# Reordering of the next group's QKV projection between the probability transposes in the attention pipeline (TensorE and ScalarE group schedules)

A Trainium2 kernel in raw Bass, reviewed for correctness before it was run.

## The reference

~~~python
import numpy as np
import jax
import jax.numpy as jnp
def _softmax(x, axis=-1):
    return jax.nn.softmax(x, axis=axis)
def _gelu(x):
    return jax.nn.gelu(x, approximate=True)
def _silu(x):
    return jax.nn.silu(x)
def _sigmoid(x):
    return jax.nn.sigmoid(x)
def _layernorm(x, axis=-1, eps=1e-05):
    m = jnp.mean(x, axis=axis, keepdims=True)
    v = jnp.var(x, axis=axis, keepdims=True)
    return (x - m) / jnp.sqrt(v + eps)
def _scatter_add(tgt, idx, src, axis=0):
    return tgt.at[idx].add(src)
def _segment_sum(src, seg, n):
    return jax.ops.segment_sum(src, seg, n)
kernel_name = 'mk_seq_postln_d2_jaxref_r8_c0657c'
def setup_inputs(seed: int=0):
    np.random.seed(seed)
    _w = jnp.asarray
    def _L0_attn_setup():
        import jax, jax.numpy as jnp
        import numpy as np
        HQ, HK, DH = (32, 8, 64)
        ROPE_BASE = 10000.0
        def _rope_tables(T, dtype):
            pos = jnp.arange(T, dtype=jnp.float32)
            inv_freq = 1.0 / ROPE_BASE ** (jnp.arange(0, DH, 2, dtype=jnp.float32) / DH)
            freqs = pos[:, None] * inv_freq[None, :]
            cos = jnp.concatenate([jnp.cos(freqs), jnp.cos(freqs)], -1).astype(dtype)
            sin = jnp.concatenate([jnp.sin(freqs), jnp.sin(freqs)], -1).astype(dtype)
            return (cos, sin)
        def _rotate_half(t):
            return jnp.concatenate([-t[..., DH // 2:], t[..., :DH // 2]], -1)
        key = jax.random.key(seed)
        k1, k2, k3, k4 = jax.random.split(key, 4)
        B, T, D = (2, 256, 256)
        std = 0.02 / np.sqrt(24)
        kv_std = std / np.sqrt(HQ / HK)
        return {'x': jax.random.normal(k1, (B, T, D), jnp.float32), 'Wq': jax.random.normal(k2, (D, HQ * DH), jnp.float32) * std, 'Wkv': jax.random.normal(k3, (D, 2 * HK * DH), jnp.float32) * kv_std, 'Wo': jax.random.normal(k4, (HQ * DH, D), jnp.float32) * std}
    _L0_attn_in = _L0_attn_setup()
    def _L0_ffn_setup():
        import jax, jax.numpy as jnp
        import numpy as np
        HIDDEN = 256
        INTER = 1024
        SCALE = 64.0
        def fwht(x):
            orig_shape = x.shape
            n = orig_shape[-1]
            x = x.reshape(-1, n)
            h = 1
            while h < n:
                x = x.reshape(-1, n // (2 * h), 2, h)
                a, b = (x[:, :, 0, :], x[:, :, 1, :])
                x = jnp.stack([a + b, a - b], axis=2).reshape(-1, n)
                h *= 2
            return (x / jnp.sqrt(jnp.asarray(n, x.dtype))).reshape(orig_shape)
        key = jax.random.key(seed)
        ks = jax.random.split(key, 8)
        inp = jax.random.normal(ks[0], (4, 256, HIDDEN), dtype=jnp.float32)
        SU_ug = jnp.where(jax.random.bernoulli(ks[1], 0.5, (HIDDEN,)), 1.0, -1.0).astype(jnp.float32)
        SU_dp = jnp.where(jax.random.bernoulli(ks[2], 0.5, (INTER,)), 1.0, -1.0).astype(jnp.float32)
        Wscale_ug = jax.random.uniform(ks[3], (2 * INTER,), jnp.float32, 0.5, 1.5)
        Wscale_dp = jax.random.uniform(ks[4], (HIDDEN,), jnp.float32, 0.5, 1.5)
        W_up = jax.random.normal(ks[5], (INTER, HIDDEN), dtype=jnp.float32) * 0.02
        W_gate = jax.random.normal(ks[6], (INTER, HIDDEN), dtype=jnp.float32) * 0.02
        W_down = jax.random.normal(ks[7], (HIDDEN, INTER), dtype=jnp.float32) * 0.02
        return {'input': inp, 'SU_ug': SU_ug, 'SU_dp': SU_dp, 'Wscale_ug': Wscale_ug, 'Wscale_dp': Wscale_dp, 'W_up': W_up, 'W_gate': W_gate, 'W_down': W_down}
    _L0_ffn_in = _L0_ffn_setup()
    def _L1_attn_setup():
        import jax, jax.numpy as jnp
        import numpy as np
        N_HEAD = 16
        key = jax.random.key(seed)
        k1, k2, k3 = jax.random.split(key, 3)
        B, T, C = (2, 256, 256)
        x = jax.random.normal(k1, (B, T, C), dtype=jnp.float32)
        w_attn = jax.random.normal(k2, (C, 3 * C), dtype=jnp.float32) * (1.0 / np.sqrt(C))
        w_proj = jax.random.normal(k3, (C, C), dtype=jnp.float32) * (1.0 / np.sqrt(C))
        return {'x': x, 'w_attn': w_attn, 'w_proj': w_proj}
    _L1_attn_in = _L1_attn_setup()
    def _L1_ffn_setup():
        import jax, jax.numpy as jnp
        import numpy as np
        H = 256
        E = 8
        TOPK = 2
        I_MOE = 128
        I_SH = 512
        def _silu_and_mul(gu):
            g, u = jnp.split(gu, 2, axis=-1)
            return jax.nn.silu(g) * u
        key = jax.random.key(seed)
        ks = jax.random.split(key, 6)
        s = lambda *sh: 1.0 / np.sqrt(sh[-2])
        hidden_states = jax.random.normal(ks[0], (2, 128, H), dtype=jnp.float32)
        w_gate = jax.random.normal(ks[1], (H, E), dtype=jnp.float32) * (1.0 / np.sqrt(H))
        w_gate_up = jax.random.normal(ks[2], (E, H, 2 * I_MOE), dtype=jnp.float32) * (1.0 / np.sqrt(H))
        w_down = jax.random.normal(ks[3], (E, I_MOE, H), dtype=jnp.float32) * (1.0 / np.sqrt(I_MOE))
        w_sh_gate_up = jax.random.normal(ks[4], (H, 2 * I_SH), dtype=jnp.float32) * (1.0 / np.sqrt(H))
        w_sh_down = jax.random.normal(ks[5], (I_SH, H), dtype=jnp.float32) * (1.0 / np.sqrt(I_SH))
        return {'hidden_states': hidden_states, 'w_gate': w_gate, 'w_gate_up': w_gate_up, 'w_down': w_down, 'w_sh_gate_up': w_sh_gate_up, 'w_sh_down': w_sh_down}
    _L1_ffn_in = _L1_ffn_setup()
    _d = {'L0_attn_x': _L0_attn_in['x'], 'L0_attn_Wq': _L0_attn_in['Wq'], 'L0_attn_Wkv': _L0_attn_in['Wkv'], 'L0_attn_Wo': _L0_attn_in['Wo'], 'L0_ffn_SU_ug': _L0_ffn_in['SU_ug'], 'L0_ffn_SU_dp': _L0_ffn_in['SU_dp'], 'L0_ffn_Wscale_ug': _L0_ffn_in['Wscale_ug'], 'L0_ffn_Wscale_dp': _L0_ffn_in['Wscale_dp'], 'L0_ffn_W_up': _L0_ffn_in['W_up'], 'L0_ffn_W_gate': _L0_ffn_in['W_gate'], 'L0_ffn_W_down': _L0_ffn_in['W_down'], 'L1_attn_w_attn': _L1_attn_in['w_attn'], 'L1_attn_w_proj': _L1_attn_in['w_proj'], 'L1_ffn_w_gate': _L1_ffn_in['w_gate'], 'L1_ffn_w_gate_up': _L1_ffn_in['w_gate_up'], 'L1_ffn_w_down': _L1_ffn_in['w_down'], 'L1_ffn_w_sh_gate_up': _L1_ffn_in['w_sh_gate_up'], 'L1_ffn_w_sh_down': _L1_ffn_in['w_sh_down']}
    _x0 = _d['L0_attn_x']
    _d['L0_attn_x'] = jax.random.normal(jax.random.fold_in(jax.random.key(seed), 1), (4, 512, 256), dtype=_x0.dtype)
    del _x0
    return _d
def reference(L0_attn_x, L0_attn_Wq, L0_attn_Wkv, L0_attn_Wo, L0_ffn_SU_ug, L0_ffn_SU_dp, L0_ffn_Wscale_ug, L0_ffn_Wscale_dp, L0_ffn_W_up, L0_ffn_W_gate, L0_ffn_W_down, L1_attn_w_attn, L1_attn_w_proj, L1_ffn_w_gate, L1_ffn_w_gate_up, L1_ffn_w_down, L1_ffn_w_sh_gate_up, L1_ffn_w_sh_down):
    def _L0_attn_ref(x, Wq, Wkv, Wo):
        import jax, jax.numpy as jnp
        import numpy as np
        HQ, HK, DH = (32, 8, 64)
        ROPE_BASE = 10000.0
        def _rope_tables(T, dtype):
            pos = jnp.arange(T, dtype=jnp.float32)
            inv_freq = 1.0 / ROPE_BASE ** (jnp.arange(0, DH, 2, dtype=jnp.float32) / DH)
            freqs = pos[:, None] * inv_freq[None, :]
            cos = jnp.concatenate([jnp.cos(freqs), jnp.cos(freqs)], -1).astype(dtype)
            sin = jnp.concatenate([jnp.sin(freqs), jnp.sin(freqs)], -1).astype(dtype)
            return (cos, sin)
        def _rotate_half(t):
            return jnp.concatenate([-t[..., DH // 2:], t[..., :DH // 2]], -1)
        B, T, D = x.shape
        g = HQ // HK
        scale = DH ** (-0.5)
        q = (x @ Wq).reshape(B, T, HQ, DH).transpose(0, 2, 1, 3)
        kv = (x @ Wkv).reshape(B, T, 2, HK, DH)
        k = kv[:, :, 0].transpose(0, 2, 1, 3)
        v = kv[:, :, 1].transpose(0, 2, 1, 3)
        k = jnp.repeat(k, g, axis=1)
        v = jnp.repeat(v, g, axis=1)
        cos, sin = _rope_tables(T, x.dtype)
        q = q * cos + _rotate_half(q) * sin
        k = k * cos + _rotate_half(k) * sin
        scores = jnp.einsum('bhqd,bhkd->bhqk', q, k) * scale
        causal = jnp.triu(jnp.ones((T, T), bool), 1)
        scores = jnp.where(causal, -jnp.inf, scores)
        attn = jax.nn.softmax(scores.astype(jnp.float32), axis=-1).astype(x.dtype)
        out = jnp.einsum('bhqk,bhkd->bhqd', attn, v)
        out = out.transpose(0, 2, 1, 3).reshape(B, T, HQ * DH)
        return out @ Wo
    def _L0_ffn_ref(input, SU_ug, SU_dp, Wscale_ug, Wscale_dp, W_up, W_gate, W_down):
        import jax, jax.numpy as jnp
        import numpy as np
        HIDDEN = 256
        INTER = 1024
        SCALE = 64.0
        def fwht(x):
            orig_shape = x.shape
            n = orig_shape[-1]
            x = x.reshape(-1, n)
            h = 1
            while h < n:
                x = x.reshape(-1, n // (2 * h), 2, h)
                a, b = (x[:, :, 0, :], x[:, :, 1, :])
                x = jnp.stack([a + b, a - b], axis=2).reshape(-1, n)
                h *= 2
            return (x / jnp.sqrt(jnp.asarray(n, x.dtype))).reshape(orig_shape)
        n = SU_ug.shape[0]
        x = input.reshape(-1, n)
        x = fwht(x * SU_ug) / SCALE
        x_up = x @ W_up.T * (Wscale_ug[:INTER] * SCALE)
        x_gate = x @ W_gate.T * (Wscale_ug[INTER:] * SCALE)
        x = jax.nn.silu(x_gate) * x_up
        x = fwht(x * SU_dp) / SCALE
        x = x @ W_down.T * (Wscale_dp * SCALE)
        return x.reshape(input.shape)
    def _L1_attn_ref(x, w_attn, w_proj):
        import jax, jax.numpy as jnp
        import numpy as np
        N_HEAD = 16
        B, T, C = x.shape
        H = N_HEAD
        D = C // H
        qkv = x @ w_attn
        q, k, v = jnp.split(qkv, 3, axis=-1)
        q = q.reshape(B, T, H, D).transpose(0, 2, 1, 3)
        k = k.reshape(B, T, H, D).transpose(0, 2, 1, 3)
        v = v.reshape(B, T, H, D).transpose(0, 2, 1, 3)
        scale = 1.0 / np.sqrt(D).astype(np.float32)
        att = jnp.einsum('bhqd,bhkd->bhqk', q, k) * scale
        causal = jnp.tril(jnp.ones((T, T), dtype=bool))
        att = jnp.where(causal[None, None, :, :], att, jnp.float32(-jnp.inf))
        att = jax.nn.softmax(att, axis=-1)
        y = jnp.einsum('bhqk,bhkd->bhqd', att, v)
        y = y.transpose(0, 2, 1, 3).reshape(B, T, C)
        return y @ w_proj
    def _L1_ffn_ref(hidden_states, w_gate, w_gate_up, w_down, w_sh_gate_up, w_sh_down):
        import jax, jax.numpy as jnp
        import numpy as np
        H = 256
        E = 8
        TOPK = 2
        I_MOE = 128
        I_SH = 512
        def _silu_and_mul(gu):
            g, u = jnp.split(gu, 2, axis=-1)
            return jax.nn.silu(g) * u
        orig_shape = hidden_states.shape
        x = hidden_states.reshape(-1, orig_shape[-1])
        router_logits = x @ w_gate
        probs = jax.nn.softmax(router_logits, axis=-1)
        topk_w, topk_ids = jax.lax.top_k(probs, TOPK)
        topk_w = topk_w / jnp.sum(topk_w, axis=-1, keepdims=True)
        combine = jnp.sum(topk_w[..., None] * jax.nn.one_hot(topk_ids, E, dtype=x.dtype), axis=1)
        gu = jnp.einsum('th,ehf->etf', x, w_gate_up)
        act = _silu_and_mul(gu)
        eo = jnp.einsum('eti,eih->eth', act, w_down)
        routed = jnp.einsum('te,eth->th', combine, eo)
        shared = _silu_and_mul(x @ w_sh_gate_up) @ w_sh_down
        return (routed + shared).reshape(orig_shape)
    x = L0_attn_x
    x = _layernorm(x + _L0_attn_ref(x, L0_attn_Wq, L0_attn_Wkv, L0_attn_Wo), axis=-1)
    x = _layernorm(x + _L0_ffn_ref(x, L0_ffn_SU_ug, L0_ffn_SU_dp, L0_ffn_Wscale_ug, L0_ffn_Wscale_dp, L0_ffn_W_up, L0_ffn_W_gate, L0_ffn_W_down), axis=-1)
    x = _layernorm(x + _L1_attn_ref(x, L1_attn_w_attn, L1_attn_w_proj), axis=-1)
    x = _layernorm(x + _L1_ffn_ref(x, L1_ffn_w_gate, L1_ffn_w_gate_up, L1_ffn_w_down, L1_ffn_w_sh_gate_up, L1_ffn_w_sh_down), axis=-1)
    return x
_drawn_inputs = setup_inputs
def setup_inputs(seed=0):
    import zlib
    import numpy as np
    out = dict(_drawn_inputs(seed))
    spreads = {}
    factors = {'L0_attn_Wq': 23.949, 'L0_attn_Wkv': 7.524, 'L0_attn_Wo': 8.0}
    for name, (base, spread) in spreads.items():
        noise = np.random.default_rng([zlib.crc32(name.encode()), seed]).standard_normal(out[name].shape)
        drawn = base * np.exp(spread * noise) if base else spread * noise
        out[name] = jnp.asarray(drawn.astype(out[name].dtype))
    for name, factor in factors.items():
        out[name] = (out[name] * factor).astype(out[name].dtype)
    return out
~~~

## The kernel before

This version passed the check below.

Parts that the change does not touch are left out, as marked.

~~~python
from contextlib import ExitStack
import numpy as np
import concourse.bass as bass
from concourse import mybir
ALU = mybir.AluOpType
ACT = mybir.ActivationFunctionType
F32 = mybir.dt.float32
BF16 = mybir.dt.bfloat16
F32R = mybir.dt.float32r
U32 = mybir.dt.uint32
AX = mybir.AxisListType.X
P = 128
B, T, D = 4, 512, 256
TT = T // P
KC = D // P
HQ, HK, DH = 32, 8, 64
G0 = HK
H1, D1 = 16, 16
HEADS = 4
G1 = H1 // HEADS
INTER = 1024
MT = INTER // P
E, TOPK, I_MOE, I_SH = 8, 2, 128, 512
SH = I_SH // P
EPS = 1e-5
MASKED = -1e30
ROPE_BASE = 10000.0
PARTS = [(0, 0), (0, 1), (1, 0)]
SCORE_BANKS = [[(3, 0)], [(2, 0)], [(1, 0), (0, 256)]]
PROB_AT = [0, 128, 384, 768]
PROBS = 1280
STAT_AT = {3: 0, 2: 1, 1: 2, 0: 3}
NARROW = 256
TURN_BANKS = [[(0, 0)], [(1, 0), (3, 384)], [(2, 0)]]
TURN_WIDTH = [512, 512, 256]
TURN_AT = {0: 0, 1: 512, 3: 896, 2: 1024}
# ... lines 37 to 49 left out
FIRST = Attention("a0", G0, DH, True, True)
SECOND = Attention("a1", G1, D1, False, False)
def build(nc, x, Wq, Wkv, Wo, SU_ug, SU_dp, Ws_ug, Ws_dp, W_up, W_gate, W_down, w_attn, w_proj,
          w_router, w_gate_up, w_down, w_sh_gate_up, w_sh_down, c_ident, c_had, c_rope, c_mask, c_experts, c_rest, out):
    with ExitStack() as ctx:
        def sem(name):
            return ctx.enter_context(nc.semaphore(name))
        def sb(name, shape, dt=F32, at=ctx):
            return at.enter_context(nc.sbuf_tensor(name, shape, dt))
        bank = [ctx.enter_context(nc.psum_tensor(f"bank{i}", [P, 512], F32)) for i in range(8)]
# ... lines 60 to 129 left out
                @block.sync
                def _(sp):
                    sp.dma_start(ident[:], c_ident).then_inc(const_in, 16)
                    sp.dma_start(rest_rows[:], c_rest).then_inc(const_in, 16)
                    sp.dma_start(mask32[:], c_mask).then_inc(const_in, 16)
                    sp.dma_start(x_cur[:], x.rearrange("b (t p) d -> b p t d", p=P)[0]).then_inc(x_loaded, 16)
                @block.vector
                def _(dve):
                    dve.memset(half[:], -0.5)
                    dve.wait_ge(const_in, 16 * 3)
                    dve.tensor_copy(ident16[:], ident[:])
                    dve.tensor_copy(mask16[:], mask32[:])
        def attention(a, stage, load_weights, first_loads, loads, raw, out_weights, scale, fetch_more=None, split_more=None):
            with ExitStack() as st:
                def tmp(name, shape, dt=F32):
                    return sb(f"{a.name}_{name}", shape, dt, st)
                def asem(name):
                    return sem(f"{a.name}_{name}")
                GR, NPV = a.groups, a.pv_groups
                NT = 3 * HEADS
                QK = HEADS + a.kv_heads
                out_tiles = GR * NPV
                width = max(a.cols, NARROW)
                w_qkv = [tmp(f"w_qkv{n}", [P, KC, GR, width], F32R) for n in range(2)]
                w_out = tmp("w_out", [P, out_tiles, D]) if out_weights is None else out_weights
                if a.rope:
                    rope = tmp("rope", [P, 2, TT, DH])
                    q_cos = tmp("q_cos", [P, 2, a.qk_cols])
                    q_sin = tmp("q_sin", [P, 2, a.qk_cols])
                KEYS = a.per_tile if a.shared_kv else HEADS
                qk = tmp("qk", [P, TT, HEADS + KEYS, a.rows])
                v_next = tmp("v_next", [P, TT, a.kv_heads, a.rows])
                v = tmp("v", [P, TT, a.kv_heads, a.rows])
                q_t = tmp("q_t", [P, a.q_stacks, T], F32R)
                k_t = [tmp(f"k_t{n}", [P, T], F32R) for n in range(2)]
                signed = None if a.shared_kv else tmp("signed", [P, T], F32R)
                probs = tmp("probs", [P, 2, PROBS])
                probs_t = tmp("probs_t", [P, HEADS, PROBS])
                nmax = tmp("nmax", [P, 2, TT])
                rowsum = tmp("rowsum", [P, 2, TT])
                rinv = tmp("rinv", [P, 2, TT])
                o_t = tmp("o_t", [P, out_tiles, T])
                if raw is None:
                    raw = o_t[:].rearrange("p k t -> p (k t)")[:, 0:KC * GR * width]
                w_raw = raw.rearrange("p (k g c) -> p k g c", k=KC, g=GR)
                s_bank, t_bank, pv_bank, misc = bank[0:3], bank[3:6], bank[6], bank[7]
                qk_bank = (t_bank[0], t_bank[1], misc) if NPV == 2 else (misc, t_bank[0])
                loaded, others_loaded, out_loaded, padded, w_rounded, w_split = (
                    asem(n) for n in ("loaded", "others_loaded", "out_loaded", "padded", "w_rounded", "w_split"))
                projected, qk_read, v_read, qk_ready, v_ready = (
                    asem(n) for n in ("projected", "qk_read", "v_read", "qk_ready", "v_ready"))
                qk_turned, qk_rounded, qk_t_ready = asem("qk_turned"), asem("qk_rounded"), asem("qk_t_ready")
                scored, maxed, exped, inverted, normalised = (
                    asem(n) for n in ("scored", "maxed", "exped", "inverted", "normalised"))
                turned, probs_t_ready, pv_done, o_ready = (
                    asem(n) for n in ("turned", "probs_t_ready", "pv_done", "o_ready"))
                out_done, sums, stats_done, var_ready, rstd_ready, normed = (
                    asem(n) for n in ("out_done", "sums", "stats_done", "var_ready", "rstd_ready", "normed"))
                C_PROJ = 1
                C_QK = 2
                C_V = TT
                C_TURNQK = a.turned
                C_EXP = 3
                C_TURN = 6
                C_PV = NPV
                C_O = 1
                C_OUT = 2
                C_PT = 3
                TURNED_READ = [1, 3]
                C_SUM = TT
                block = st.enter_context(nc.Block())
                def over_groups(eng, group):
                    with eng.Fori(0, B) as b:
                        group(b, 0, b * GR, True, False)
                        with eng.Fori(1, GR - 1) as g:
                            group(b, g, b * GR + g, False, False)
                        group(b, GR - 1, b * GR + (GR - 1), False, True)
                @block.sync
                def _(sp):
                    if load_weights:
                        load_weights(sp, w_raw, w_out, rope, loaded, others_loaded, out_loaded)
                    if fetch_more:
                        fetch_more(sp, None)
                    fetch_x(sp, stage, normed, fetch_more if split_more else None)
                @block.tensor
                def _(pe):
                    def project(i, t, g):
                        if t == 0:
                            pe.wait_ge(w_split, g + 1)
                        pe.wait_ge(qk_read, i * TT + t + C_PROJ)
                        pe.wait_ge(v_read, i * TT + t + C_PROJ)
                        n, terms = 0, 3 * KC
                        for s, m in PARTS:
                            for kc in range(KC):
                                mm = pe.matmul(misc[:, 0:width], x_t[s][:, kc, t * P:(t + 1) * P], w_qkv[m][:, kc, g, :],
                                               start=(n == 0), stop=(n == terms - 1))
                                n += 1
                        mm.then_inc(projected, 1)
                    def turn_qk(i, after=None):
                        if a.rope:
                            pe.wait_ge(qk_ready, i * TT + TT + C_QK)
                        else:
                            pe.wait_ge(qk_read, i * TT + TT + C_PROJ)
                        for n in range(a.turned):
                            at = 0 if n else HEADS
                            at += (n - 1) * a.per_tile if n else 0
                            if qk_bank[n] is misc:
                                pe.wait_ge(v_read, i * TT + TT + C_PROJ)
                            elif after is not None:
                                pe.wait_ge(probs_t_ready, after * NT + 3 * 2 + t_bank.index(qk_bank[n]) + 1 + C_PT)
                            for t in range(TT):
                                src = qk[:, t, at:at + a.per_tile, :].rearrange("p h r -> p (h r)")
                                mm = pe.transpose(qk_bank[n][:, t * P:(t + 1) * P], src, ident[:])
                            mm.then_inc(qk_turned, 1)
                    def score(i, h):
                        pe.wait_ge(qk_t_ready, i * a.stacks + (2 + h if a.shared_kv else 2))
                        at = 0 if a.q_stacks > 1 else h * a.rows
                        rows = P if a.q_stacks > 1 else a.rows
                        for c, tiles in enumerate(SCORE_BANKS):
                            pe.wait_ge(exped, i * NT + 3 * (h - 1) + c + 1 + C_EXP)
                            for t, col in tiles:
                                n = (t + 1) * P
                                wide = max(n, NARROW)
                                for m in range(2):
                                    pe.matmul(s_bank[c][:, col:col + wide],
                                              q_t[at:at + rows, h if a.q_stacks > 1 else 0, t * P:(t + 1) * P],
                                              k_t[m][at:at + rows, 0:wide], start=(m == 0), stop=False)
                                mm = pe.matmul(s_bank[c][:, col + n - P:col + n], ident16[:], mask16[:],
                                               start=False, stop=True)
                            mm.then_inc(scored, 1)
                    def turn(i, h, after_qk=None):
                        pe.wait_ge(normalised, i * HEADS + h + 1)
                        for c, tiles in enumerate(TURN_BANKS):
                            if NPV == 2 and after_qk is not None and c < 2:
                                pe.wait_ge(qk_t_ready, after_qk * a.stacks + TURNED_READ[c])
                            pe.wait_ge(probs_t_ready, i * NT + 3 * (h - 1) + c + 1 + C_PT)
                            for kt, col in tiles:
                                for t in range(kt, TT):
                                    mm = pe.transpose(t_bank[c][:, col + (t - kt) * P:col + (t - kt + 1) * P],
                                                      probs[:, h % 2, PROB_AT[t] + kt * P:PROB_AT[t] + (kt + 1) * P],
                                                      ident[:])
                            mm.then_inc(turned, 1)
                    def pv(i, n):
                        tile, last_pair = 2 * n // a.per_tile, (2 * n + 2) % a.per_tile == 0
                        pe.wait_ge(probs_t_ready, i * NT + 3 * (2 * n + 2) + C_PT)
                        pe.wait_ge(v_ready, i * TT + TT + C_V)
                        pe.wait_ge(o_ready, i * NPV + tile + C_O)
                        for kt in range(TT):
                            for h in (2 * n, 2 * n + 1):
                                at = (h % a.per_tile) * a.rows
                                w = (TT - kt) * P
                                mm = pe.matmul(pv_bank[at:at + a.rows, kt * P:T], v[:, kt, h % a.kv_heads, :],
                                               probs_t[:, h, TURN_AT[kt]:TURN_AT[kt] + w],
                                               start=(kt == 0), stop=(kt == TT - 1))
                        if last_pair:
                            mm.then_inc(pv_done, 1)
                    def group(b, g, i, first, last):
                        ng = 0 if last else g + 1
                        if first:
                            pe.wait_ge(sums, b * TT - TT + 2 + C_SUM)
                            pe.wait_ge(qk_t_ready, (i + 1) * a.stacks)
                            project(i + 1, 0, ng)
                        if last:
                            pe.wait_ge(probs_t_ready, i * NT - 3 + C_PT)
                            if NPV == 2:
                                pe.wait_ge(qk_t_ready, i * a.stacks + 3)
                            turn_x(pe, stage * B + b + 1, t_bank)
                            score(i, 1)
                            pe.wait_ge(x_t_ready, (stage * B + b + 2) * KC)
                            turn(i - 1, 3)
                        elif not first:
                            turn(i - 1, 3, i)
                            score(i, 1)
                        if not first:
                            pe.wait_ge(qk_t_ready, (i + 1) * a.stacks)
                            project(i + 1, 0, ng)
                            pv(i - 1, 1)
                        turn(i, 0, i if first else None)
                        if first:
                            score(i, 2)
                            turn(i, 1)
                            project(i + 1, 1, ng)
                            project(i + 1, 2, ng)
                            turn(i, 2)
                            project(i + 1, 3, ng)
                        else:
                            project(i + 1, 1, ng)
                            score(i, 2)
                            turn(i, 1)
                            project(i + 1, 2, ng)
                            turn(i, 2)
                            project(i + 1, 3, ng)
                        score(i, 3)
                        turn_qk(i + 1, i)
                        if first:
                            pe.wait_ge(sums, b * TT + C_SUM)
                        pv(i, 0)
                        score(i + 1, 0)
                        if last:
                            turn(i, 3, i + 1)
                            score(i + 1, 1)
                            pv(i, 1)
                            pe.wait_ge(o_ready, i * NPV + NPV + C_O)
                            pe.wait_ge(qk_read, (i + 2) * TT + C_PROJ)
                            pe.wait_ge(v_read, (i + 2) * TT + C_PROJ)
                            if stage == 0:
                                pe.wait_ge(out_loaded, 16)
                            pe.wait_ge(qk_t_ready, (i + 2) * a.stacks)
                            for n, dst in enumerate((misc, pv_bank)):
                                for t in (2 * n, 2 * n + 1):
                                    for k in range(out_tiles):
                                        mm = pe.matmul(dst[:, (t % 2) * D:(t % 2) * D + D], o_t[:, k, t * P:(t + 1) * P],
                                                       w_out[:, k, :], start=(k == 0), stop=(k == out_tiles - 1))
                                mm.then_inc(out_done, 1)
                    pe.sem_inc(qk_turned, C_TURNQK)
                    pe.sem_inc(turned, C_TURN)
                    pe.sem_inc(pv_done, C_PV)
                    pe.sem_inc(out_done, C_OUT)
                    if stage == 0:
                        turn_x(pe, 0, t_bank)
                        pe.wait_ge(x_t_ready, KC)
                    for t in range(TT):
                        project(0, t, 0)
                    turn_qk(0)
                    score(0, 0)
                    score(0, 1)
                    over_groups(pe, group)
                @block.scalar
                def _(act):
                    def read_v(i, t):
                        act.wait_ge(qk_read, i * TT + t + 1 + C_PROJ)
                        act.wait_ge(v_ready, (i - 1) * TT + t + 1 + C_V)
                        act.copy(v_next[:, t, :, 0:a.dh], misc[:, a.qk_cols:a.cols].rearrange(
                            "p (h d) -> p h d", h=a.kv_heads)).then_inc(v_read, 1)
                    def round_qk(i, n):
                        act.wait_ge(qk_turned, i * a.turned + n + 1 + C_TURNQK)
                        if n == 0:
                            act.copy(k_t[0][:], qk_bank[0][:]).then_inc(qk_rounded, 1)
                        elif a.shared_kv:
                            for j in range(2):
                                act.copy(q_t[0:64, 2 * (n - 1) + j, :], qk_bank[n][64 * j:64 * j + 64, :]).then_inc(qk_rounded, 1)
                        else:
                            act.activation(signed[:], qk_bank[n][:], ACT.Copy, scale=rest_rows[:, 1:2]).then_inc(
                                qk_rounded, 1)
                    def exp(i, h, banks=range(3)):
                        act.wait_ge(turned, i * NT + 3 * (h - 2) + 3 + C_TURN)
                        for c, tiles in [(c, SCORE_BANKS[c]) for c in banks]:
                            act.wait_ge(maxed, i * NT + 3 * h + c + 1)
                            for t, col in tiles:
                                w, s = (t + 1) * P, STAT_AT[t]
                                e = act.activation(probs[:, h % 2, PROB_AT[t]:PROB_AT[t] + w], s_bank[c][:, col:col + w],
                                                   ACT.Exp, bias=nmax[:, h % 2, s:s + 1],
                                                   accum_out=rowsum[:, h % 2, s:s + 1])
                            e.then_inc(exped, 1)
                    def take_turned(i, h):
                        if h % a.per_tile == 0:
                            act.wait_ge(pv_done, (i - 1) * NPV + h // a.per_tile + 1 + C_PV)
                        for c, w in enumerate(TURN_WIDTH):
                            act.wait_ge(turned, i * NT + 3 * h + c + 1 + C_TURN)
                            act.copy(probs_t[:, h, 512 * c:512 * c + w], t_bank[c][:, 0:w]).then_inc(probs_t_ready, 1)
                    def take_pv(b, g, i, n):
                        act.wait_ge(pv_done, i * NPV + n + 1 + C_PV)
                        act.wait_ge(out_done, b * 2 + C_OUT)
                        act.copy(o_t[:, g * NPV + n, :], pv_bank[:]).then_inc(o_ready, 1)
                    def group(b, g, i, first, last):
                        if last:
                            round_x(act, stage * B + b + 1, t_bank)
                        if not first:
                            exp(i, 0)
                            take_turned(i - 1, 3)
                            exp(i, 1)
                            take_pv(b, g - 1, i - 1, NPV - 1)
                        if first:
                            take_turned(i, 0)
                            take_turned(i, 1)
                            read_v(i + 1, 0)
                            exp(i, 2)
                            read_v(i + 1, 1)
                            read_v(i + 1, 2)
                            take_turned(i, 2)
                            read_v(i + 1, 3)
                        else:
                            read_v(i + 1, 0)
                            take_turned(i, 0)
                            read_v(i + 1, 1)
                            exp(i, 2)
                            take_turned(i, 1)
                            read_v(i + 1, 2)
                            take_turned(i, 2)
                            read_v(i + 1, 3)
                        exp(i, 3, [0, 1])
                        round_qk(i + 1, 0)
                        round_qk(i + 1, 1)
                        exp(i, 3, [2])
                        if NPV == 2:
                            take_pv(b, g, i, 0)
                            round_qk(i + 1, 2)
                        if last:
                            exp(i + 1, 0)
                            take_turned(i, 3)
                            exp(i + 1, 1)
                            take_pv(b, g, i, NPV - 1)
                    act.sem_inc(exped, C_EXP)
                    act.sem_inc(v_read, C_PROJ)
                    act.sem_inc(o_ready, C_O)
                    act.sem_inc(probs_t_ready, C_PT)
                    def round_weights(g):
                        act.activation(w_qkv[0][:, :, g, 0:HEADS * a.dh], w_raw[:, :, g, 0:HEADS * a.dh], ACT.Copy, scale=scale)
                        act.copy(w_qkv[0][:, :, g, HEADS * a.dh:], w_raw[:, :, g, HEADS * a.dh:]).then_inc(w_rounded, 1)
                    if stage == 0:
                        round_x(act, 0, t_bank)
                    act.wait_ge(loaded if stage == 0 else early_in, first_loads)
                    round_weights(0)
                    act.wait_ge(padded, 1)
                    for t in range(TT):
                        read_v(0, t)
                    for n in range(a.turned):
                        round_qk(0, n)
                    exp(0, 0)
                    if stage == 0:
                        act.wait_ge(others_loaded, loads)
                    for g in range(1, 3):
                        round_weights(g)
                    exp(0, 1)
                    for g in range(3, GR):
                        round_weights(g)
                    over_groups(act, group)
                @block.vector
                def _(dve):
                    def take_qk(i, t):
                        dve.wait_ge(projected, i * TT + t + 1)
                        src = misc[:, 0:a.qk_cols].rearrange("p (h d) -> p h d", h=QK)
                        if not a.rope:
                            if t == 0:
                                dve.wait_ge(qk_turned, i * a.turned + C_TURNQK)
                            dve.tensor_copy(qk[:, t, :, 0:a.dh], src)
                            dve.tensor_copy(qk[:, t, :, a.dh:], src).then_inc(qk_read, 1)
                            return
                        dve.wait_ge(qk_ready, i * TT + t - 1 + C_QK)
                        hd = DH // 2
                        cos = rope[:, 0, t:t + 1, :].to_broadcast([P, QK, DH])
                        sin_lo = rope[:, 1, t:t + 1, 0:hd].to_broadcast([P, QK, hd])
                        sin_hi = rope[:, 1, t:t + 1, hd:DH].to_broadcast([P, QK, hd])
                        by_cos = q_cos[:, t % 2, :].rearrange("p (h d) -> p h d", h=QK)
                        by_sin = q_sin[:, t % 2, :].rearrange("p (h d) -> p h d", h=QK)
                        dve.tensor_tensor(by_cos, src, cos, ALU.mult)
                        dve.tensor_tensor(by_sin[:, :, 0:hd], src[:, :, hd:DH], sin_lo, ALU.mult)
                        dve.tensor_tensor(by_sin[:, :, hd:DH], src[:, :, 0:hd], sin_hi, ALU.mult).then_inc(qk_read, 1)
                    def maxima(i, h):
                        for c, tiles in enumerate(SCORE_BANKS):
                            dve.wait_ge(scored, i * NT + 3 * h + c + 1)
                            for t, col in tiles:
                                s = STAT_AT[t]
                                m = dve.tensor_reduce(nmax[:, h % 2, s:s + 1], s_bank[c][:, col:col + (t + 1) * P], AX,
                                                      ALU.max, negate=True)
                            m.then_inc(maxed, 1)
                    def normalise(i, h):
                        dve.wait_ge(exped, i * NT + 3 * h + 3 + C_EXP)
                        dve.reciprocal(rinv[:, h % 2, :], rowsum[:, h % 2, :]).then_inc(inverted, 1)
                        dve.wait_ge(inverted, i * HEADS + h + 1)
                        for t in reversed(range(TT)):
                            s = STAT_AT[t]
                            at = probs[:, h % 2, PROB_AT[t]:PROB_AT[t] + (t + 1) * P]
                            m = dve.tensor_scalar(at, at, rinv[:, h % 2, s:s + 1], None, ALU.mult)
                        m.then_inc(normalised, 1)
                    def rest_qk(i, n):
                        if n == 0:
                            dve.wait_ge(qk_rounded, i * a.stacks + 1)
                            dve.tensor_tensor(k_t[1][:], qk_bank[0][:], k_t[0][:].bitcast(F32),
                                              ALU.subtract).then_inc(qk_t_ready, 1)
                        elif a.shared_kv:
                            for j in range(2):
                                h = 2 * (n - 1) + j
                                dve.wait_ge(qk_rounded, i * a.stacks + 2 * n + 1)
                                dve.tensor_tensor(q_t[64:128, h, :], qk_bank[n][64 * j:64 * j + 64, :],
                                                  q_t[0:64, h, :].bitcast(F32), ALU.subtract).then_inc(qk_t_ready, 1)
                        else:
                            dve.wait_ge(qk_rounded, i * a.stacks + 2)
                            dve.scalar_tensor_tensor(q_t[:, 0, :], qk_bank[n][:], rest_rows[:, 0:1], signed[:].bitcast(F32),
                                                     ALU.mult, ALU.add).then_inc(qk_t_ready, 1)
                    def group(b, g, i, first, last):
                        if last:
                            rest_x(dve, stage * B + b + 1, t_bank)
                        if NPV == 2 and not first:
                            rest_qk(i, 2)
                        if first:
                            take_qk(i + 1, 0)
                        if not first:
                            maxima(i, 1)
                            normalise(i, 0)
                            take_qk(i + 1, 0)
                            normalise(i, 1)
                            take_qk(i + 1, 1)
                        maxima(i, 2)
                        if first:
                            take_qk(i + 1, 1)
                        take_qk(i + 1, 2)
                        normalise(i, 2)
                        take_qk(i + 1, 3)
                        maxima(i, 3)
                        rest_qk(i + 1, 0)
                        rest_qk(i + 1, 1)
                        normalise(i, 3)
                        maxima(i + 1, 0)
                        if last:
                            if NPV == 2:
                                rest_qk(i + 1, 2)
                            maxima(i + 1, 1)
                            normalise(i + 1, 0)
                            normalise(i + 1, 1)
                            for n, src in enumerate((misc, pv_bank)):
                                dve.wait_ge(out_done, b * 2 + n + 1 + C_OUT)
                                for t in (2 * n, 2 * n + 1):
                                    dve.tensor_tensor(x_all[:, b * TT + t, :], src[:, (t % 2) * D:(t % 2) * D + D],
                                                      x_all[:, b * TT + t, :], ALU.add).then_inc(sums, 1)
                                norm_rows(dve, b, n, sums, b * TT + 2 * n + 2 + C_SUM, stats_done, var_ready, rstd_ready, normed)
                    dve.sem_inc(qk_read, C_PROJ)
                    dve.sem_inc(sums, C_SUM)
                    if a.rows != a.dh:
                        dve.memset(v_next[:, :, :, a.dh:], 0.0).then_inc(padded, 1)
                    else:
                        dve.sem_inc(padded, 1)
                    def rest_weights(g):
                        q = slice(0, HEADS * a.dh)
                        dve.wait_ge(w_rounded, g + 1)
                        dve.scalar_tensor_tensor(w_qkv[1][:, :, g, q], w_raw[:, :, g, q], scale,
                                                 w_qkv[0][:, :, g, q].bitcast(F32), ALU.mult, ALU.subtract)
                        dve.tensor_tensor(w_qkv[1][:, :, g, HEADS * a.dh:], w_raw[:, :, g, HEADS * a.dh:],
                                          w_qkv[0][:, :, g, HEADS * a.dh:].bitcast(F32), ALU.subtract).then_inc(w_split, 1)
                    if stage == 0:
                        rest_x(dve, 0, t_bank)
                        dve.wait_ge(loaded, first_loads)
                    rest_weights(0)
                    for t in range(TT):
                        take_qk(0, t)
                    for n in range(a.turned):
                        rest_qk(0, n)
                    maxima(0, 0)
                    for g in range(1, 3):
                        rest_weights(g)
                    maxima(0, 1)
                    normalise(0, 0)
                    for g in range(3, GR):
                        rest_weights(g)
                    normalise(0, 1)
                    dve.wait_ge(x_in, 16)
                    over_groups(dve, group)
                @block.gpsimd
                def _(pool):
                    def add_rotated(i, t):
                        pool.wait_ge(qk_read, i * TT + t + 1 + C_PROJ)
                        if t == 0:
                            pool.wait_ge(qk_turned, i * a.turned + C_TURNQK)
                        pool.tensor_tensor(qk[:, t, 0:QK, :].rearrange("p h d -> p (h d)"), q_cos[:, t % 2, :],
                                           q_sin[:, t % 2, :], ALU.add)
                        pool.tensor_tensor(qk[:, t, QK, :], q_cos[:, t % 2, HEADS * DH:], q_sin[:, t % 2, HEADS * DH:],
                                           ALU.add).then_inc(qk_ready, 1)
                    def place_v(i):
                        pool.wait_ge(v_read, i * TT + TT + C_PROJ)
                        pool.wait_ge(pv_done, i * NPV + C_PV)
                        pool.sem_inc(passed, 1)
                        for t in range(TT):
                            pool.tensor_copy(v[:, t], v_next[:, t]).then_inc(v_ready, 1)
                    def group(b, g, i, first, last):
                        place_v(i)
                        if a.rope:
                            for t in range(TT):
                                add_rotated(i + 1, t)
                        if split_more and (first or last):
                            split_more(pool, b, last)
# ... lines 600 to 623 left out
        FIRST_ROWS = 3 + 5
# ... lines 625 to 747 left out
        def feed_forward(name, stage, units, experts, unit_weights, down, store, w_router=None, zero_early=None, fetch_early=None):
            with ExitStack() as st:
# ... lines 750 to 757 left out
                RING = units if not experts else SH + 2
# ... lines 759 to 780 left out
                C_UNIT = 2
                C_HID = 2
                C_SUM = TT
                C_LOGITS = 1
                ROUTER_OWN = 4 * TT + 5
# ... lines 786 to 970 left out
        AT_SHARED = E * KC
        AT_DOWN = AT_SHARED + KC * 2 * I_SH // D
        AT_DOWN_SHARED = AT_DOWN + E
        KINDS = [(0, AT_SHARED), (AT_SHARED, AT_DOWN), (AT_DOWN, AT_DOWN_SHARED), (AT_DOWN_SHARED, AT_DOWN_SHARED + SH)]
        PIECES = AT_DOWN_SHARED + SH
# ... lines 976 to 1015 left out
_INS = ["L0_attn_x", "L0_attn_Wq", "L0_attn_Wkv", "L0_attn_Wo", "L0_ffn_SU_ug", "L0_ffn_SU_dp", "L0_ffn_Wscale_ug",
        "L0_ffn_Wscale_dp", "L0_ffn_W_up", "L0_ffn_W_gate", "L0_ffn_W_down", "L1_attn_w_attn", "L1_attn_w_proj",
        "L1_ffn_w_gate", "L1_ffn_w_gate_up", "L1_ffn_w_down", "L1_ffn_w_sh_gate_up", "L1_ffn_w_sh_down"]
def constants():
# ... lines 1020 to 1027 left out
    return {
# ... lines 1029 to 1032 left out
        "c_experts": np.tile(np.arange(E, dtype=np.float32), (P, 1)),
        "c_rest": np.concatenate([rest, 1 - 2 * rest], 1),
    }
def kernel(**inputs):
# ... lines 1037 to 1040 left out
    for name, a in [(n, inputs[n]) for n in _INS] + list(constants().items()):
        a = np.ascontiguousarray(a)
        arrays[f"in_{name}_dram"] = a
        args.append(nc.dram_tensor(f"in_{name}_dram", a.shape, mybir.dt.from_np(a.dtype), kind="ExternalInput").ap())
    out = nc.dram_tensor("out_dram", (B, T, D), F32, kind="ExternalOutput").ap()
# ... lines 1046 to 1049 left out
~~~

## The change

The change issues the projections of the next head group earlier inside each attention group, so that TensorE has independent matmuls to run while it waits for normalised probabilities or for a transpose bank to be emptied. In the first group of a batch, `project(i + 1, 1, ng)` moves ahead of `turn(i, 1)`. In the other groups, projections 2 and 3 each move ahead of a transpose, and ScalarE's `read_v` calls move the same way so that `misc` is released in time.

~~~diff
--- before.py
+++ after.py
@@ -306,20 +306,20 @@
                             pv(i - 1, 1)
                         turn(i, 0, i if first else None)
                         if first:
                             score(i, 2)
+                            project(i + 1, 1, ng)
                             turn(i, 1)
-                            project(i + 1, 1, ng)
                             project(i + 1, 2, ng)
                             turn(i, 2)
                             project(i + 1, 3, ng)
                         else:
                             project(i + 1, 1, ng)
                             score(i, 2)
+                            project(i + 1, 2, ng)
                             turn(i, 1)
-                            project(i + 1, 2, ng)
+                            project(i + 1, 3, ng)
                             turn(i, 2)
-                            project(i + 1, 3, ng)
                         score(i, 3)
                         turn_qk(i + 1, i)
                         if first:
                             pe.wait_ge(sums, b * TT + C_SUM)
@@ -412,12 +412,12 @@
                             read_v(i + 1, 0)
                             take_turned(i, 0)
                             read_v(i + 1, 1)
                             exp(i, 2)
+                            read_v(i + 1, 2)
                             take_turned(i, 1)
-                            read_v(i + 1, 2)
+                            read_v(i + 1, 3)
                             take_turned(i, 2)
-                            read_v(i + 1, 3)
                         exp(i, 3, [0, 1])
                         round_qk(i + 1, 0)
                         round_qk(i + 1, 1)
                         exp(i, 3, [2])
~~~

## The check

The check is the build for the chip, then a run in the instruction-level simulator with its race detector on. The run must end, and the outputs must be finite and agree with the reference within bounds. The ways it can end:

A. it passes
B. a data race: two accesses to the same memory (SBUF, PSUM or DRAM) that nothing orders, a PSUM bank conflict among them
C. a semaphore race: a wait that different increments can meet, or an increment or clear that is not ordered with a wait and can change what the wait sees
D. deadlock or hang: instructions wait on each other for ever, whether the build finds the cycle, the simulator stops, or the run times out
E. NaN or inf turns up in an output or on the way
F. wrong values: finite, but they differ from the reference by more than the check allows
G. a read of memory that was never written or still holds another tile's data, or an access out of bounds
H. the build refuses the kernel: no space, an operand or instruction that the hardware rules do not allow, or a check of the builder such as low-precision accumulation
I. the chip stops the program with an error

## The review, before the run

The engines run hand-written in-order streams joined by semaphores. The change alters no address, shape or arithmetic; it only moves calls within the PE and ACT streams. The main question is whether each moved wait can still be met by work that is not queued behind it.

**Release rule for `misc`.** `project(i, t, g)` waits `qk_read >= i * TT + t + C_PROJ` and `v_read >= i * TT + t + C_PROJ`. With the initial increment of 1, projection t needs both `take_qk(i, t-1)` on DVE and `read_v(i, t-1)` on ACT to have finished.

**Middle and last groups (else branch).**
- The new PE order is project 1, score 2, project 2, turn 1, project 3, turn 2.
- The new ACT order is read_v 0, take_turned 0, read_v 1, exp 2, read_v 2, take_turned 1, read_v 3, take_turned 2.
- Project 2 needs read_v 1, which sits behind take_turned 0, and turn 0 is already issued.
- Project 3 needs read_v 2, which sits behind exp 2. That needs turn 0 and `maxima(i, 2)`, both served by earlier PE work.
- Turn 2 needs take_turned 1, whose turn 1 is earlier. Read_v 3 needs `take_qk(i+1, 3)`, behind `normalise(i, 2)`, and exp 2 is done by then.
- The Pool rotations for rope need only `pv(i-1)` and earlier `take_qk` calls. This branch has no cycle.

**First group of each batch.** The new PE order is turn 0, score 2, **project 1, turn 1**, project 2, turn 2, project 3. The ACT branch for `first` is not in the diff and still reads `take_turned(i, 0)`, `take_turned(i, 1)`, `read_v(i + 1, 0)`, `exp(i, 2)`.

Numbers for stage 0, b = 0, i = 0:
- PE at `project(1, 1)` waits `v_read >= 1*4 + 1 + 1 = 6`. The count is 1 from `act.sem_inc(v_read, C_PROJ)` plus 4 from the prologue's `read_v(0, t)`, which is 5. The sixth increment is `read_v(1, 0)`.
- ACT reaches `read_v(1, 0)` only after `take_turned(0, 1)`, whose first wait is `turned >= 0 + 3 + 0 + 1 + 6 = 10`. The count is 6 from `C_TURN` plus 3 from `turn(0, 0)`, which is 9.
- The tenth increment is the first bank of `turn(0, 1)`, now behind `project(1, 1)` on PE.

PE waits on ACT and ACT waits on PE. No other increment of `v_read` or `turned` appears in the shown attention code. In the old order, turn 1 came before project 1, which let take_turned 1 and then read_v 0 proceed.

**Is the point reached?** Yes.
- `turn(0, 0)` has its normalisation from the prologue and `probs_t_ready` from `C_PT = 3`.
- `score(0, 2)` needs `exped` up to 9, and the prologue supplies 3 + 3 + 3.
- `project(1, 0)` needs `v_read >= 5` and `qk_read >= 5`, both met.

DVE finishes `take_qk(1, 0)` and `maxima(0, 2)`, then stops in `take_qk(1, 1)` with `projected` at 5 against a wait for 6. Pool stops in `add_rotated(1, 1)`. SP's output work needs later `normed` counts. No engine can break the cycle.

**Races and banks.** `misc` writes stay guarded by `qk_read` and `v_read`, and the third rope `turn_qk` target waits for all four `read_v`. The `t_bank` turns keep their `probs_t_ready` waits. Everything executed before the stall is in the old order, so no new overlap arises first.

**Values, space, uninitialised reads.** No operand, dtype or allocation changed.

The place that deserves least trust is the `if first:` branch, where PE was reordered and ACT was not.

Chances: A 2%, B 1%, C 1%, D 95%, E 0%, F 0%, G 0%, H 1%, I 0%.

Forecast: D

## The result

The version deadlocked.

~~~text
DeadlockException: Deadlock detected!
simulate(): machine quiescent with 20 timeline(s) still parked — deadlock:
  core 0 I-1343: parked on SemWait { wait: SyncWait { sync_type: semaphore, id: 128, ant_name: Some("a0_turned"), wait_mode: sem_ge_reg, wait_value: None, wait_reg: Some("Activation_tmp_1340") }, receive_overhead_ns: 8 }
  core 0 I-1345: parked on DeviceAcquire { device: Engine { engine: Activation, component: WAIT_STAGE }, role: OTHER, parts: DeviceParts { mask: 65535, mode: 0 } }
  core 0 I-2000: parked on SemWait { wait: SyncWait { sync_type: semaphore, id: 115, ant_name: Some("a0_projected"), wait_mode: sem_ge_reg, wait_value: None, wait_reg: Some("DVE_tmp_1997") }, receive_overhead_ns: 11 }
  core 0 I-2590: parked on SemWait { wait: SyncWait { sync_type: semaphore, id: 116, ant_name: Some("a0_qk_read"), wait_mode: sem_ge_reg, wait_value: None, wait_reg: Some("Pool_tmp_2587") }, receive_overhead_ns: 35 }
  core 0 I-2591: parked on DeviceAcquire { device: Engine { engine: Pool, component: WAIT_STAGE }, role: OTHER, parts: DeviceParts { mask: 65535, mode: 0 } }
  core 0 I-2593: parked on DeviceAcquire { device: Engine { engine: Pool, component: WAIT_STAGE }, role: OTHER, parts: DeviceParts { mask: 65535, mode: 0 } }
  core 0 I-316: parked on DeviceAcquire { device: Engine { engine: PE, component: WAIT_STAGE }, role: OTHER, parts: DeviceParts { mask: 65535, mode: 0 } }
  core 0 I-316: parked on SemWait { wait: SyncWait { sync_type: semaphore, id: 117, ant_name: Some("a0_v_read"), wait_mode: sem_ge_reg, wait_value: None, wait_reg: Some("PE_tmp_312") }, receive_overhead_ns: 29 }
  core 0 I-317: parked on DeviceAcquire { device: Engine { engine: PE, component: WAIT_STAGE }, role: OTHER, parts: DeviceParts { mask: 65535, mode: 0 } }
  core 0 I-318: parked on DeviceAcquire { device: Engine { engine: PE, component: WAIT_STAGE }, role: OTHER, parts: DeviceParts { mask: 65535, mode: 0 } }
  core 0 I-319: parked on DeviceAcquire { device: Engine { engine: PE, component: WAIT_STAGE }, role: OTHER, parts: DeviceParts { mask: 65535, mode: 0 } }
  core 0 I-320: parked on DeviceAcquire { device: Engine { engine: PE, component: WAIT_STAGE }, role: OTHER, parts: DeviceParts { mask: 65535, mode: 0 } }
  core 0 I-321: parked on DeviceAcquire { device: Engine { engine: PE, component: WAIT_STAGE }, role: OTHER, parts: DeviceParts { mask: 65535, mode: 0 } }
  core 0 I-323: parked on DeviceAcquire { device: Engine { engine: PE, component: WAIT_STAGE }, role: OTHER, parts: DeviceParts { mask: 65535, mode: 0 } }
[cut]
~~~

## The repair

A later version passed the same check. Against the failing version:

~~~diff
--- before.py
+++ after.py
@@ -123,22 +123,22 @@
                 dve.wait_ge(x_rounded, n * KC + kc + 1)
                 dve.tensor_tensor(x_t[1][:, kc, :], banks[kc][:], x_t[0][:, kc, :].bitcast(F32),
                                   ALU.subtract).then_inc(x_t_ready, 1)
         with ExitStack() as st:
             mask32 = sb("mask32", [P, P], F32, st)
             const_in = sem("const_in")
             with nc.Block() as block:
                 @block.sync
                 def _(sp):
+                    sp.dma_start(x_cur[:], x.rearrange("b (t p) d -> b p t d", p=P)[0]).then_inc(x_loaded, 16)
                     sp.dma_start(ident[:], c_ident).then_inc(const_in, 16)
                     sp.dma_start(rest_rows[:], c_rest).then_inc(const_in, 16)
                     sp.dma_start(mask32[:], c_mask).then_inc(const_in, 16)
-                    sp.dma_start(x_cur[:], x.rearrange("b (t p) d -> b p t d", p=P)[0]).then_inc(x_loaded, 16)
                 @block.vector
                 def _(dve):
                     dve.memset(half[:], -0.5)
                     dve.wait_ge(const_in, 16 * 3)
                     dve.tensor_copy(ident16[:], ident[:])
                     dve.tensor_copy(mask16[:], mask32[:])
         def attention(a, stage, load_weights, first_loads, loads, raw, out_weights, scale, fetch_more=None, split_more=None):
             with ExitStack() as st:
                 def tmp(name, shape, dt=F32):
@@ -301,20 +301,20 @@
                             turn(i - 1, 3, i)
                             score(i, 1)
                         if not first:
                             pe.wait_ge(qk_t_ready, (i + 1) * a.stacks)
                             project(i + 1, 0, ng)
                             pv(i - 1, 1)
                         turn(i, 0, i if first else None)
                         if first:
                             score(i, 2)
+                            turn(i, 1)
                             project(i + 1, 1, ng)
-                            turn(i, 1)
                             project(i + 1, 2, ng)
                             turn(i, 2)
                             project(i + 1, 3, ng)
                         else:
                             project(i + 1, 1, ng)
                             score(i, 2)
                             project(i + 1, 2, ng)
                             turn(i, 1)
                             project(i + 1, 3, ng)
~~~

## Which parts matter

Each of these was run through the same check:

- only the part of the repair at lines 132 to 132 (from `sp.dma_start(ident[:], c_ident).then_inc(const_in, 16)`) of the failing version: failed with a data race ("RaceCondition: Single-core race (core 0) / WRITE(x_cur) without proper synchronization with prior op WRITE(x_cur) that updates x_loaded to 16, but this WRITE only waited on x_loaded >= 0. Both are SDMA packets (numbered per (queue, engine) ring, over the whole run, in the order their producers registered them): prior is packets on HWDGE queue of SP (qSPDynamicHW) engines 0,1,2,3,4,5,6,7,8,9,10,11,12,13,14,15 (#0 on engine 0); current is packets on HWDGE queue of SP (qSPDynamicHW) engines 0,1,2,3,4,5,6,7,8,9,10,11,12,13,14,15 (#4 on engine 0): same ring (")
- only the part of the repair at lines 135 to 135 (from `sp.dma_start(x_cur[:], x.rearrange("b (t p) d -> b p t d", p=P)[0]).th`) of the failing version: deadlocked, as before
- only the part of the repair at lines 310 to 311 (from `project(i + 1, 1, ng)`) of the failing version: passed the check

## Why

The fault is the exchange of `project(i + 1, 1, ng)` and `turn(i, 1)` in TensorE's `if first:` branch, with no matching change in ScalarE's `first` branch.

**The two orders in code.**
- TensorE: `project(i + 1, 0, ng)`, `turn(i, 0, ...)`, `score(i, 2)`, `project(i + 1, 1, ng)`, `turn(i, 1)`.
- ScalarE: `take_turned(i, 0)`, `take_turned(i, 1)`, `read_v(i + 1, 0)`, `exp(i, 2)`.

On TensorE the projection now stands before `turn(i, 1)`. On ScalarE `take_turned(i, 1)` stands before `read_v(i + 1, 0)`.

**Counts for b = 0, i = 0.**
- `project(1, 1, ng)` waits for `v_read` to reach 1*4 + 1 + 1 = 6. The initial `act.sem_inc(v_read, C_PROJ)` and the four prologue `read_v(0, t)` give 5. The sixth comes from `read_v(1, 0)`.
- `take_turned(0, 1)` waits for `turned` to reach 0 + 3 + 0 + 1 + 6 = 10. `C_TURN` gives 6 and `turn(0, 0)` gives 3, so 9. The tenth comes from the first bank of `turn(0, 1)`.

TensorE, at `project(1, 1)`, waits for `read_v(1, 0)`, which ScalarE has not reached. ScalarE, at `take_turned(0, 1)`, waits for `turn(0, 1)`, which TensorE has not reached. In-order streams cannot step over either wait. `turn(0, 1)` had what it needed: `normalise(0, 1)` runs in the prologue and `take_turned(0, 0)` empties the banks. Only its place in the stream held it.

**The message agrees.** The report shows PE parked on `a0_v_read` and Activation on `a0_turned`. The other two waits follow from these.
- VectorE has done `take_qk(1, 0)` and sits in `take_qk(1, 1)`, with `projected` at 5 against 6, so it is parked on `a0_projected`.
- Pool sits in `add_rotated(1, 1)`, with `qk_read` at 6 against 7, so it is parked on `a0_qk_read`.

**The repair.** The swap at lines 310 to 311 puts `turn(i, 1)` back before `project(i + 1, 1, ng)`. That part alone passed the check. It is a cure: once `turn(i, 1)` is issued, `take_turned(i, 1)` can finish, `read_v(i + 1, 0)` follows, and the projection's wait is met.

The rest of the failing change stays in the repaired version: the new `else` order on TensorE and the moved `read_v` calls on ScalarE. That order is therefore not at fault.

The two lines that move the `x_cur` load to the head of the sync queue have nothing to do with the deadlock. They belong together. The added line alone makes two unordered writes to `x_cur`, which the race detector refused. The removed line alone still deadlocked. Both together, without the swap, were not run.

**Not settled.** The report gives the wait values as registers, so the trip comes from the counting and not from the tool. The run without the `x_cur` load is reported only as "deadlocked, as before". Its parked waits are not printed, and a missing `x_loaded` increment might have stopped it elsewhere. Keeping the new TensorE order and moving `read_v(i + 1, 0)` ahead of `take_turned(i, 1)` on ScalarE would also break this cycle by the counts, not run.

## On a chip

By the code, a chip would hang too, since the shown attention code has no other increment of either semaphore that could meet the two waits. The Trainium skill's page Debugging Trainium Hangs lists unsatisfiable semaphore waits among the usual causes of a kernel hang, and it describes such an execute ending in a timeout. No chip run is shown.

## The review in hindsight

The forecast was right, and so was the place. The deciding step was to see that the ScalarE branch for `first` "is not in the diff", and then to set its order beside TensorE's with counts: `v_read` 5 against 6 and `turned` 9 against 10. The review also checked that the stall is reached, by counting increments for `project(1, 0)`, `turn(0, 0)` and `score(0, 2)`; it left out their waits on `sums`, `w_split` and `qk_t_ready`, which the prologue meets. It named the secondary stops on `projected` and in `add_rotated(1, 1)`, and both match the report.

Its clearance of the middle and last groups is borne out, because the version with only the first-branch swap undone passed.

Small flaws remain. "SP's output work needs later `normed` counts" was stated as fact, but the body of `fetch_x` is not printed. The sentence that the Pool rotations "need only" `pv(i-1)` and earlier `take_qk` calls leaves out Pool's waits on `v_read` and `qk_turned`, which earlier work meets. The verdict needed neither: the cycle closes between TensorE and ScalarE alone, and the shown attention code has no other increment of `v_read` or `turned`.

## What to carry to other kernels

When a call moves in one engine's in-order stream, write the partner engine's stream beside it for every branch, and check that each moved wait is met by something not queued behind it. Here the `else` branch was reordered on both engines and held, while the `first` branch was reordered on TensorE only and deadlocked. Count the semaphores with real numbers on the first trip, prologue increments included. When a fix moves a DMA, treat the added and the removed line as one step: the added line alone was refused as a race.
